# A change to a kernel

A Trainium2 kernel in raw Bass. Each change is traced through the code before it is run; then its result is given, and at the end why.

## The reference

~~~python
import numpy as np
import jax
import jax.numpy as jnp
def _softmax(x, axis=-1):
    return jax.nn.softmax(x, axis=axis)
def _gelu(x):
    return jax.nn.gelu(x, approximate=True)
def _silu(x):
    return jax.nn.silu(x)
def _sigmoid(x):
    return jax.nn.sigmoid(x)
def _layernorm(x, axis=-1, eps=1e-05):
    m = jnp.mean(x, axis=axis, keepdims=True)
    v = jnp.var(x, axis=axis, keepdims=True)
    return (x - m) / jnp.sqrt(v + eps)
def _scatter_add(tgt, idx, src, axis=0):
    return tgt.at[idx].add(src)
def _segment_sum(src, seg, n):
    return jax.ops.segment_sum(src, seg, n)
kernel_name = 'mk_cond_resid_d1_seqx_r4_102d6b'
def setup_inputs(seed: int=0):
    np.random.seed(seed)
    _w = jnp.asarray
    def _rec_inputs():
        import jax
        import jax.numpy as jnp
        _rk = jax.random.key(seed)
        x = -7.109e-05 + 0.9999 * jax.random.normal(jax.random.fold_in(_rk, 1), (64, 64, 512), jnp.float32)
        _lenS = 64 - jax.random.randint(jax.random.fold_in(_rk, 7), (64,), 0, max(1, 64 // 4) + 1, jnp.int32)
        _lenS2 = 64 - jax.random.randint(jax.random.fold_in(_rk, 8), (64,), 0, max(1, 64 // 4) + 1, jnp.int32)
        itok_B_1_198 = jax.random.randint(jax.random.fold_in(_rk, 11), (64,), 1, 199, jnp.int32)
        return (x, itok_B_1_198)
    x, itok_B_1_198 = _rec_inputs()
    def _L0_cond_setup():
        import jax, jax.numpy as jnp
        import numpy as np
        B, C, T = (128, 64, 512)
        S, D = (200, 64)
        key = jax.random.key(seed)
        k1, k2, k3 = jax.random.split(key, 3)
        x = jax.random.normal(k1, (B, C, T), dtype=jnp.float32)
        conditions = jax.random.randint(k2, (B,), 0, S, dtype=jnp.int64)
        weights = jax.random.normal(k3, (S, C, D), dtype=jnp.float32) / jnp.sqrt(jnp.float32(C))
        return {'x': x, 'conditions': conditions, 'weights': weights}
    _L0_cond_all = _L0_cond_setup()
    _L0_cond_in = {k: v for k, v in _L0_cond_all.items() if k in ('weights',)}
    del _L0_cond_all
    return {'x': x, 'itok_B_1_198': itok_B_1_198, 'L0_cond_weights': _L0_cond_in['weights']}
def reference(x, itok_B_1_198, L0_cond_weights):
    import jax
    import jax.numpy as jnp
    def _L0_cond_ref(x, conditions, weights):
        import jax, jax.numpy as jnp
        import numpy as np
        B, C, T = (128, 64, 512)
        S, D = (200, 64)
        w = weights[conditions]
        return jnp.einsum('bct,bcd->bdt', x, w)
    x = x + _L0_cond_ref(x, itok_B_1_198, L0_cond_weights)
    return x
_drawn_inputs = setup_inputs
def setup_inputs(seed=0):
    import zlib
    import numpy as np
    out = dict(_drawn_inputs(seed))
    spreads = {}
    factors = {}
    for name, (base, spread) in spreads.items():
        noise = np.random.default_rng([zlib.crc32(name.encode()), seed]).standard_normal(out[name].shape)
        drawn = base * np.exp(spread * noise) if base else spread * noise
        out[name] = jnp.asarray(drawn.astype(out[name].dtype))
    for name, factor in factors.items():
        out[name] = (out[name] * factor).astype(out[name].dtype)
    return out
~~~

## The kernel

This version passes the check below.

~~~python
import concourse.bass as bass
from concourse import mybir
from contextlib import ExitStack
PAIR = 2
def conditioned_residual_kernel(nc: bass.Bass, x: bass.AP, conditions: bass.AP, table: bass.AP, out: bass.AP):
    fp32 = mybir.dt.float32
    i32 = mybir.dt.int32
    ALU = mybir.AluOpType
    P, PAIRS, T = x.shape
    B = conditions.shape[1]
    C = D = P // PAIR
    Q = 32
    K = C // Q
    TURNS = PAIRS // 4
    SETS = 2
    EARLY = 2
    ctx = ExitStack()
    with ctx:
        def sbuf(name, shape, dtype):
            return ctx.enter_context(nc.sbuf_tensor(name, shape, dtype))
        def semaphore(name):
            return ctx.enter_context(nc.semaphore(name))
        x_sb = sbuf("x_sb", [P, PAIRS, T], fp32)
        y_sb = sbuf("y_sb", [P, PAIRS, T], fp32)
        condition = sbuf("condition", [Q, B], i32)
        condition_of = sbuf("condition_of", [P, Q], i32)
        piece = sbuf("piece", [P, K], fp32)
        table_row = sbuf("table_row", [P, 1], i32)
        gathered = sbuf("gathered", [P, D * Q], fp32)
        w_all = sbuf("w_all", [P, D, PAIRS], fp32)
        product = [[ctx.enter_context(nc.psum_tensor(f"product{s}_{h}", [P, 2, T], fp32)) for h in range(PAIR)]
                   for s in range(SETS)]
        x_loaded = [semaphore(f"x_loaded{turn}") for turn in range(TURNS)]
        condition_loaded = semaphore("condition_loaded")
        condition_cleared = semaphore("condition_cleared")
        pieces_set = semaphore("pieces_set")
        condition_turned = semaphore("condition_turned")
        rows_known = semaphore("rows_known")
        gather_started = semaphore("gather_started")
        w_gathered = semaphore("w_gathered")
        identity_added = semaphore("identity_added")
        w_ready = semaphore("w_ready")
        multiplied = semaphore("multiplied")
        moved_by_act = semaphore("moved_by_act")
        moved_by_dve = semaphore("moved_by_dve")
        stored = semaphore("stored")
        block = ctx.enter_context(nc.Block())
        def halves(h):
            return slice(h * C, (h + 1) * C)
        def pairs_of(turn):
            return slice(4 * turn, 4 * turn + 4)
        @block.sync
        def _(sp):
            for turn in range(TURNS):
                if turn == EARLY:
                    sp.wait_ge(gather_started, 1)
                sp.dma_start(x_sb[:, pairs_of(turn), :], x[:, pairs_of(turn), :]).then_inc(x_loaded[turn], 16)
            for turn in range(TURNS):
                sp.wait_ge(moved_by_act, turn + 1)
                sp.wait_ge(moved_by_dve, turn + 1)
                sp.dma_start(out[:, pairs_of(turn), :], y_sb[:, pairs_of(turn), :]).then_inc(stored, 16)
            sp.wait_ge(stored, 16 * TURNS)
        @block.scalar
        def _(act):
            act.wait_ge(condition_cleared, 1)
            act.dma_start(condition[0:1, :], conditions).then_inc(condition_loaded, 16)
            for turn in range(TURNS):
                act.wait_ge(multiplied, turn + 1)
                nc.scalar.copy(y_sb[:, 4 * turn:4 * turn + 2, :], product[turn % SETS][0][:, :, :]
                               ).then_inc(moved_by_act, 1)
        @block.gpsimd
        def _(pool):
            for q in range(P // Q):
                nc.gpsimd.memset(piece[q * Q:(q + 1) * Q, 0:1], float(1 - q % K)).then_inc(pieces_set, 1)
            pool.wait_ge(rows_known, 1)
            nc.gpsimd.indirect_dma_start(gathered[:, :], None, table,
                                         bass.IndirectOffsetOnAxis(ap=table_row[:, 0:1], axis=0),
                                         engine_sem=gather_started).then_inc(w_gathered, 16)
        @block.tensor
        def _(pe):
            pe.wait_ge(w_ready, 1)
            for turn in range(TURNS):
                pe.wait_ge(x_loaded[turn], 16)
                if turn >= SETS:
                    pe.wait_ge(moved_by_act, turn - SETS + 1)
                    pe.wait_ge(moved_by_dve, turn - SETS + 1)
                for j in range(2):
                    for g in range(2):
                        for h in range(PAIR):
                            n = 4 * turn + 2 * j + g
                            product_of = nc.tensor.matmul(product[turn % SETS][h][halves(g), j, :],
                                                          w_all[halves(h), :, n], x_sb[halves(h), n, :],
                                                          start=True, stop=True)
                product_of.then_inc(multiplied, 1)
        @block.vector
        def _(dve):
            nc.vector.memset(condition[:, :], 0).then_inc(condition_cleared, 1)
            for q in range(P // Q):
                nc.vector.memset(piece[q * Q:(q + 1) * Q, 1:2], float(q % K)).then_inc(pieces_set, 1)
            dve.wait_ge(condition_loaded, 16)
            for q in range(P // Q):
                nc.vector.transpose(condition_of[q * Q:(q + 1) * Q, :], condition[:, q // K:B:PAIR]
                                    ).then_inc(condition_turned, 1)
            dve.wait_ge(pieces_set, 2 * (P // Q))
            dve.wait_ge(condition_turned, P // Q)
            nc.vector.tensor_scalar(table_row[:, :], condition_of[:, 0:1], float(K), piece[:, 1:2],
                                    ALU.mult, ALU.add).then_inc(rows_known, 1)
            dve.wait_ge(w_gathered, 16)
            diagonal = bass.AP(gathered, 0, [[D * Q, P], [Q + 1, Q], [Q * Q, K]])
            nc.vector.tensor_tensor(diagonal, diagonal, piece[:, :].unsqueeze(1).to_broadcast([P, Q, K]), ALU.add
                                    ).then_inc(identity_added, 1)
            dve.wait_ge(identity_added, 1)
            nc.vector.transpose(w_all[:, :, :], gathered[:, :].rearrange("p (d c) -> p d c", d=D)
                                ).then_inc(w_ready, 1)
            for turn in range(TURNS):
                dve.wait_ge(multiplied, turn + 1)
                nc.vector.tensor_copy(y_sb[:, 4 * turn + 2:4 * turn + 4, :], product[turn % SETS][1][:, :, :]
                                      ).then_inc(moved_by_dve, 1)
def kernel(x, itok_B_1_198, L0_cond_weights):
    import numpy as np
    import concourse.bacc as bacc
    from concourse.bass_utils import run_bass_kernel_spmd
    nc = bacc.Bacc("TRN2", target_bir_lowering=False, num_devices=1)
    B, C, T = x.shape
    S, _, D = L0_cond_weights.shape
    Q = 32
    x_laid = np.asarray(x).reshape(B // PAIR, PAIR, C, T).transpose(1, 2, 0, 3).reshape(PAIR * C, B // PAIR, T)
    table = np.asarray(L0_cond_weights).reshape(S, C // Q, Q, D).transpose(0, 1, 3, 2).reshape(S * (C // Q), D * Q)
    arrays = {"x": np.ascontiguousarray(x_laid),
              "conditions": np.ascontiguousarray(itok_B_1_198).reshape(1, B),
              "weights": np.ascontiguousarray(table)}
    args = [nc.dram_tensor(name, a.shape, mybir.dt.from_np(a.dtype), kind="ExternalInput").ap()
            for name, a in arrays.items()]
    out = nc.dram_tensor("out", x_laid.shape, mybir.dt.float32, kind="ExternalOutput").ap()
    conditioned_residual_kernel(nc, *args, out)
    result = run_bass_kernel_spmd(nc, [arrays], core_ids=[0])
    laid = np.asarray(result.results[0]["out"]).reshape(2, D, B // 8, PAIR, 2, T)
    return np.ascontiguousarray(laid.transpose(2, 4, 0, 3, 1, 5)).reshape(B, D, T)
~~~

## The check

Each version is built for the chip and then run in the instruction-level simulator with its race detector on. The run must end, and the outputs must be finite and agree with the reference within bounds. A version can fail by a data race, a semaphore race, a deadlock, NaN or inf, wrong values, a read of memory that it has not written, or a refusal by the build. The simulator fills memory that was never written with NaN and refuses most reads of bytes that still belong to an earlier tile. The race detector takes semaphore waits and drains, with what follows from them, as order. Queue order serves between TensorE's matmuls and transposes, except in the row-tile case below; on another engine it does not order a compute instruction's write after an earlier compute instruction's read, whatever the distance. It also counts as data races, when nothing orders them, two engines on one PSUM bank and 32-partition quadrant, reads included; two matmuls from different row tiles of one tiling mode into one bank and quadrant; and two Pool instructions in which different Q7 cores both read or both write the same 16 partitions, the cores being counted from each operand's start partition. A wait on an engine's compute instruction covers its earlier compute instructions. Most reads of SBUF or PSUM bytes last written under another tensor's name are refused, padding included.

## Change 1, to the kernel above

~~~diff
--- before.py
+++ after.py
@@ -14,6 +14,7 @@
     TURNS = PAIRS // 4
     SETS = 2
     EARLY = 2
+    TILED = TURNS // 2
     ctx = ExitStack()
     with ctx:
         def sbuf(name, shape, dtype):
@@ -28,6 +29,7 @@
         table_row = sbuf("table_row", [P, 1], i32)
         gathered = sbuf("gathered", [P, D * Q], fp32)
         w_all = sbuf("w_all", [P, D, PAIRS], fp32)
+        w_diag = sbuf("w_diag", [P, PAIRS - 4 * TILED, PAIR * D], fp32)
         product = [[ctx.enter_context(nc.psum_tensor(f"product{s}_{h}", [P, 2, T], fp32)) for h in range(PAIR)]
                    for s in range(SETS)]
         x_loaded = [semaphore(f"x_loaded{turn}") for turn in range(TURNS)]
@@ -40,6 +42,8 @@
         w_gathered = semaphore("w_gathered")
         identity_added = semaphore("identity_added")
         w_ready = semaphore("w_ready")
+        w_zeroed = semaphore("w_zeroed")
+        w_placed = semaphore("w_placed")
         multiplied = semaphore("multiplied")
         moved_by_act = semaphore("moved_by_act")
         moved_by_dve = semaphore("moved_by_dve")
@@ -65,6 +69,13 @@
             act.wait_ge(condition_cleared, 1)
             act.dma_start(condition[0:1, :], conditions).then_inc(condition_loaded, 16)
             for turn in range(TURNS):
+                if turn < TILED:
+                    later = slice(4 * turn, 4 * turn + 4)
+                    act.wait_ge(w_ready, 1)
+                    for h in range(PAIR):
+                        nc.scalar.copy(w_diag[halves(h), later, h * D:(h + 1) * D],
+                                       w_all[halves(h), :, pairs_of(TILED + turn)].rearrange("p d n -> p n d")
+                                       ).then_inc(w_placed, 1)
                 act.wait_ge(multiplied, turn + 1)
                 nc.scalar.copy(y_sb[:, 4 * turn:4 * turn + 2, :], product[turn % SETS][0][:, :, :]
                                ).then_inc(moved_by_act, 1)
@@ -72,6 +83,8 @@
         def _(pool):
             for q in range(P // Q):
                 nc.gpsimd.memset(piece[q * Q:(q + 1) * Q, 0:1], float(1 - q % K)).then_inc(pieces_set, 1)
+            pool.wait_ge(pieces_set, 2 * (P // Q))
+            nc.gpsimd.memset(w_diag[halves(1), :, 0:D], 0.0).then_inc(w_zeroed, 1)
             pool.wait_ge(rows_known, 1)
             nc.gpsimd.indirect_dma_start(gathered[:, :], None, table,
                                          bass.IndirectOffsetOnAxis(ap=table_row[:, 0:1], axis=0),
@@ -84,10 +97,18 @@
                 if turn >= SETS:
                     pe.wait_ge(moved_by_act, turn - SETS + 1)
                     pe.wait_ge(moved_by_dve, turn - SETS + 1)
+                if turn == TILED:
+                    pe.wait_ge(w_zeroed, 2)
+                if turn >= TILED:
+                    pe.wait_ge(w_placed, PAIR * (turn - TILED + 1))
                 for j in range(2):
                     for g in range(2):
+                        n = 4 * turn + 2 * j + g
+                        if turn >= TILED:
+                            product_of = nc.tensor.matmul(product[turn % SETS][j][:, g, :], w_diag[:, n - 4 * TILED, :],
+                                                          x_sb[:, n, :], start=True, stop=True)
+                            continue
                         for h in range(PAIR):
-                            n = 4 * turn + 2 * j + g
                             product_of = nc.tensor.matmul(product[turn % SETS][h][halves(g), j, :],
                                                           w_all[halves(h), :, n], x_sb[halves(h), n, :],
                                                           start=True, stop=True)
@@ -97,6 +118,7 @@
             nc.vector.memset(condition[:, :], 0).then_inc(condition_cleared, 1)
             for q in range(P // Q):
                 nc.vector.memset(piece[q * Q:(q + 1) * Q, 1:2], float(q % K)).then_inc(pieces_set, 1)
+            nc.vector.memset(w_diag[halves(0), :, D:PAIR * D], 0.0).then_inc(w_zeroed, 1)
             dve.wait_ge(condition_loaded, 16)
             for q in range(P // Q):
                 nc.vector.transpose(condition_of[q * Q:(q + 1) * Q, :], condition[:, q // K:B:PAIR]
@@ -134,5 +156,7 @@
     out = nc.dram_tensor("out", x_laid.shape, mybir.dt.float32, kind="ExternalOutput").ap()
     conditioned_residual_kernel(nc, *args, out)
     result = run_bass_kernel_spmd(nc, [arrays], core_ids=[0])
-    laid = np.asarray(result.results[0]["out"]).reshape(2, D, B // 8, PAIR, 2, T)
-    return np.ascontiguousarray(laid.transpose(2, 4, 0, 3, 1, 5)).reshape(B, D, T)
+    laid = np.asarray(result.results[0]["out"])
+    tiled = laid[:, :B // 4].reshape(2, D, B // 16, PAIR, 2, T).transpose(2, 4, 0, 3, 1, 5).reshape(B // 2, D, T)
+    whole = laid[:, B // 4:].reshape(PAIR, D, B // 4, T).transpose(2, 0, 1, 3).reshape(B // 2, D, T)
+    return np.concatenate([tiled, whole])
~~~

### Trace

1. The diff, hunk by hunk.
 - Constants: `TILED = TURNS // 2`.
 - Buffers: `w_diag` `[P, PAIRS - 4 * TILED, PAIR * D]` fp32 in SBUF. PSUM is not altered.
 - Semaphores: `w_zeroed`, `w_placed`.
 - ACT: in the first TILED turns, a wait on `w_ready` and two copies from `w_all` to `w_diag`, each incrementing `w_placed`.
 - Pool: a wait on `pieces_set`, then a memset of the lower-left blocks of `w_diag`.
 - PE: waits on `w_zeroed` and `w_placed`; for `turn >= TILED`, one full-array matmul per pair into `product[...][j][:, g, :]`; `n` is computed earlier.
 - DVE: a memset of the upper-right blocks.
 - Host: the output is unpacked in two halves.

2. Sizes. `x` is (64, 64, 512), so B = 64, P = 128, PAIRS = 32, TURNS = 8, TILED = 4, C = D = 64, Q = 32, K = 2. `w_diag` is [128, 16, 128], 8 KiB per partition. `x_sb` and `y_sb` take 64 KiB each, `gathered` and `w_all` 8 KiB each; with small tensors the total is about 153 KiB, far under the roughly 208 KiB usable. The four `product` tensors take two banks each, all eight, as before.

3. Is every byte of `w_diag` written before PE reads it? Pool writes partitions 64-127, columns 0-63, all 16 pairs. DVE writes partitions 0-63, columns 64-127, all 16. ACT with h=0 writes partitions 0-63, columns 0-63; with h=1, partitions 64-127, columns 64-127. Its `later` runs 0:4, 4:8, 8:12, 12:16 for turns 0 to 3. The four blocks tile the tensor without overlap, so no two writers share bytes either.

4. Are the placed weights the right ones? At ACT turn 0, `pairs_of(TILED + turn)` is pairs 16..19, placed at indices 0..3. At PE turn 4, j=g=0, n = 16 and `n - 4 * TILED` = 0. At turn 7 the last n is 31, index 15. Source `[64, 64, 4]` rearranged to `p n d` gives `[64, 4, 64]`, equal to the output shape. Partitions are taken from dim 0 on both sides and later dims are steps inside the row, so the ScalarE operands are legal.

5. Do the semaphores order those writes before the reads? `pe.wait_ge(w_zeroed, 2)` needs both increments, one from Pool and one from DVE; no other increment exists. At turn 4 PE waits for `w_placed` 2, at turn 5 for 4, at turn 7 for 8. ACT alone increments it, twice per turn, and ScalarE's queue is strict FIFO, so count 2k means the first k turns of copies have ended. ACT reads `w_all` after `act.wait_ge(w_ready, 1)`, whose increment is on the transpose that writes `w_all`. PE's concurrent reading of `w_all` is only a second read.

6. Could ACT and PE wait on each other? ACT turn 0 places weights, then waits for `multiplied` 1, which PE reaches from `w_ready` and `x_loaded[0]`. All eight `w_placed` increments come before ACT's wait for `multiplied` 4, that is, PE turn 3. PE turn 4 needs moved counts 3, already reachable then; turn 7 needs 6. No cycle arises.

7. Could Pool's new wait stall the gather? `pieces_set` gets 4 from Pool's memsets and 4 from DVE's. DVE's four have no wait before them. The total is 8, so the wait at 8 admits no alternative set of increments. `rows_known` needs only DVE's work and the condition DMA; the gather follows the new memset, and SP's `gather_started` wait is merely later.

8. Are Pool instructions in conflict between cores? Counted from the start partition, the `piece` memset at 96 has core 0 on 96-111, while the `w_diag` memset starting at 64 has core 2 there. Both write. `pool.wait_ge(pieces_set, 2 * (P // Q))` stands between them.

9. The neighbour on the other side is `indirect_dma_start`, with no wait for the memset's completion. The memset reads nothing and writes `w_diag` on 64-127; the Q7 cores read `table_row` for the gather and the DMA engines write `gathered`. There is no shared memory, and no pair of core reads or core writes to data partitions. The skill places the SWDGE descriptor rings on partitions 0-15 and 16-31, outside 64-127. A checker that charged the gather's destination to the cores would see an overlap, but the data is moved by SDMA, not by the cores. A small doubt remains here.

10. The matmul. Stationary `[128, 128]`, moving `[128, 512]`, output `[128, 512]` fp32 in exactly one bank, legal. Since `w_diag` is block diagonal, output partition h*64+d is the product for batch 2n+h. Zeros times finite `x` add 0. The identity was added in `gathered` before `w_all`, so the residual is still included.

11. PSUM at the change of mode. Turn 4 writes set 0, last used by row-tiled turn 2. `moved_by_act >= 3` and `moved_by_dve >= 3` mean both readers of turn 2 finished, and those waited for `multiplied` 3, which covers turn 2's matmuls. Turn 3's set 1 occupies other banks while it is read. Turn 5 waits for 4 of each, so set 1 is likewise clear. Within a whole turn, each (j, g) has its own bank, with `start=True`; no accumulation spans matmuls.

12. `multiplied` stays one per turn: `product_of` is the matmul of j=1, g=1 when the inner loops end, `continue` included. Eight increments match ACT's and DVE's waits 1..8.

13. Host layout. For whole turns ACT puts j=0 at y index 4t+g and DVE puts j=1 at 4t+2+g, so the index is n. `laid[:, 16:]` reshaped (2, 64, 16, 512) and transposed (2, 0, 1, 3) gives pair, h, d, T: batches 32..63. For tiled turns the axes are (g, d, t, h, j, T), reshaped with B // 16 = 4; the transpose gives t, j, g, h, d, hence batch 8t+4j+2g+h = 2n+h, batches 0..31. `concatenate` restores the order.

14. DVE's new memset precedes `condition_loaded` and touches bytes no other DVE instruction uses; it has no inputs, so the two-input hang rule does not apply. ACT's new copies precede the `y_sb` copies with no shared bytes.

15. Weighing: no fault is found. The riskiest new access is PE's first read of `w_diag` at turn 4, with three writers; `pe.wait_ge(w_zeroed, 2)` and `pe.wait_ge(w_placed, PAIR * (turn - TILED + 1))` close it. The remaining doubt is the Pool memset beside the gather in step 9. The forecast is that the version passes.

Verdict before the run: it passes the check (chance of passing: 86 in 100).

### Result

The version passed the check. It also gave the right result on a Trainium2 chip.

## Why change 1 passed

A near version failed with a data race:

~~~text
RaceCondition: Serialization hazard (Pool instruction with Q7 core 0 writing SBUF partitions 96-111 then Pool instruction with Q7 core 2 writing SBUF partitions 96-111): the earlier instruction is Pool instruction #8 and engine Pool is only synchronized with Pool instructions through #4 when the current instruction issues; two Q7 cores both reading, or both writing, the same 16 SBUF partitions at the same time can corrupt data and hang the Pool engine (seen on trn2 hardware). Make the Pool engine wait for the earlier instruction's completion before it issues the current one.
Earlier instruction:
[cut]
~~~

From that version to this one:

~~~diff
--- before.py
+++ after.py
@@ -84,4 +84,5 @@
             for q in range(P // Q):
                 nc.gpsimd.memset(piece[q * Q:(q + 1) * Q, 0:1], float(1 - q % K)).then_inc(pieces_set, 1)
+            pool.wait_ge(pieces_set, 2 * (P // Q))
             nc.gpsimd.memset(w_diag[halves(1), :, 0:D], 0.0).then_inc(w_zeroed, 1)
             pool.wait_ge(rows_known, 1)
~~~

The place most easily broken is the Pool queue, where a memset of `w_diag[halves(1), :, 0:D]`, partitions 64-127, follows the four memsets of `piece`. Cores are counted from each operand's start partition. The `piece` memset with q = 3 starts at 96, so core 0 writes 96-111 there. The `w_diag` memset starts at 64, so core 2 writes 96-111. Pool's queue does not hold one core back until another has finished, so only a wait on the earlier instructions' completion or an explicit drain orders the two.

`pool.wait_ge(pieces_set, 2 * (P // Q))` is that wait. It asks for 8, and `pieces_set` gets exactly 4 increments from Pool and 4 from DVE, so 8 means that all four Pool memsets have ended.

The near version lacks only this line. Its message names core 0 and core 2 both writing SBUF partitions 96-111, with Pool synchronized with itself only through an earlier instruction. That fits the `piece` memset at 96 and the `w_diag` memset.

PE's reads of `w_diag` are closed by `pe.wait_ge(w_zeroed, 2)` and `pe.wait_ge(w_placed, PAIR * (turn - TILED + 1))`.

The trace in hindsight. The forecast was right. Step 8 decided it: it counted core 0 on 96-111 for `piece` and core 2 on the same partitions for the `w_diag` memset, and named the wait between them, which is the line the near version lacks. Step 5 closed the reads of `w_diag`, step 11 the reuse of the PSUM sets and step 13 the host layout. The doubt left in step 9, the memset beside the gather, is settled for the simulator by its pass; the run on the chip gave the right result. Step 7 is false in one detail: `rows_known` needs more than DVE's work and the condition DMA, since `dve.wait_ge(pieces_set, 2 * (P // Q))` stands before it and so it also needs Pool's four `piece` memsets. Those have no wait before them, so the step's conclusion stands.

To carry over. When a Pool compute instruction is added after others on Pool, count the Q7 cores from each operand's start partition; where different cores write the same 16 partitions, look for a Pool wait on the earlier instruction's completion, even if the tensors differ.
